# A change to a kernel

A Trainium2 kernel in raw Bass. Each change is traced through the code before it is run; then its result is given, and at the end why.

## The inputs

From the reference program:

~~~python
kernel_name = 'mk_cond_seq_d2_seqx_r4_9a159a'
~~~

The reference program's inputs, by name, type and shape:

~~~text
x: float32 [64, 64, 256]
cond_1024: float32 [64, 256]
mask_BxS_bf0: bool [64, 64]
L0_cond_Wqkv: float32 [256, 768]
L0_cond_Wproj: float32 [256, 256]
L0_cond_bproj: float32 [256]
L0_cond_W1: float32 [256, 1024]
L0_cond_b1: float32 [1024]
L0_cond_W2: float32 [1024, 256]
L0_cond_b2: float32 [256]
L0_cond_g1: float32 [256]
L0_cond_be1: float32 [256]
L0_cond_g2: float32 [256]
L0_cond_be2: float32 [256]
L0_cond_Wada: float32 [256, 1536]
L0_cond_bada: float32 [1536]
L1_cond_w_adaln1: float32 [512, 256]
L1_cond_b_adaln1: float32 [512]
L1_cond_w_adaln2: float32 [512, 256]
L1_cond_b_adaln2: float32 [512]
L1_cond_wq: float32 [256, 256]
L1_cond_bq: float32 [256]
L1_cond_wk: float32 [256, 256]
L1_cond_bk: float32 [256]
L1_cond_wv: float32 [256, 256]
L1_cond_bv: float32 [256]
L1_cond_wo: float32 [256, 256]
L1_cond_bo: float32 [256]
L1_cond_w1: float32 [1024, 256]
L1_cond_b1: float32 [1024]
L1_cond_w2: float32 [256, 1024]
L1_cond_b2: float32 [256]
~~~

## The kernel

This version passes the check below. Parts that the changes do not touch are left out, as marked.

~~~python
from contextlib import ExitStack
import numpy as np
import concourse.bass as bass
from concourse import mybir
F32 = mybir.dt.float32
F32R = mybir.dt.float32r
BF16 = mybir.dt.bfloat16
U8 = mybir.dt.uint8
ALU = mybir.AluOpType
ACT = mybir.ActivationFunctionType
AX = mybir.AxisListType
P = 128
NSEQ, S, D = 64, 64, 256
H, HD = 16, 16
MLP = 1024
BS = 8
NB = NSEQ // BS
BT = BS * S
NT = BT // P
KT = D // P
# ... lines 21 to 27 stand in the diff
MASKED = -1e30
SCALE = HD ** -0.5
COLS = {}
# ... lines 31 to 37 stand in the diff
class Step:
    def __init__(self, attn, mlp, nxt, before_attn=None, before_mlp=None, late=False):
        self.attn, self.mlp, self.nxt = attn, mlp, nxt
# ... lines 41 to 43 left out
def odd_step(i, last=False):
    nxt = (2 * i + 1, 1, i) if last else (2 * i + 1, 0, i + 1)
    return Step((2 * i, 1, i - 1), (2 * i - 1, 0, i), nxt, (0, i), (1, i - 2), late=last)
def schedule(eng, step):
# ... lines 48 to 54 stand in the diff
    step(odd_step(NB - 1, last=True))
    step(Step((2 * NB - 1, 1, NB - 1), (2 * NB - 2, 1, NB - 2), None, (1, NB - 2), (0, NB - 1)))
    step(Step(None, (2 * NB - 1, 1, NB - 1), None, (1, NB - 1), (1, NB - 2)))
def wait(eng, sem, value):
    if isinstance(value, int) and value <= 0:
        return
    eng.wait_ge(sem, value)
def build(nc, a, out):
    with ExitStack() as ctx:
        def sb(name, shape, dt=F32):
            return ctx.enter_context(nc.sbuf_tensor(name, shape, dt))
        def sem(name):
            return ctx.enter_context(nc.semaphore(name))
# ... lines 68 to 73 stand in the diff
        wqkv = [[sb(f"wqkv{l}_{part}", [P, KT, 3 * D], F32R) for part in ("hi", "lo")] for l in range(2)]
        wproj = [[sb(f"wproj{l}_{part}", [P, KT, D], F32R) for part in ("hi", "lo")] for l in range(2)]
        w1 = [[sb(f"w1_{l}_{part}", [P, KT, MLP], F32R) for part in ("hi", "lo")] for l in range(2)]
        w2 = [sb(f"w2_{l}", [P, MC, D]) for l in range(2)]
        mod_mul = sb("mod_mul", [P, 2, 2, KT, NSEQ])
        mod_add = sb("mod_add", [P, 2, 2, KT, NSEQ])
# ... lines 80 to 89 stand in the diff
        xn = sb("xn", [P, NT, D])
        xm = [sb(f"xm_{part}", [P, KT, BT], F32R) for part in ("hi", "lo")]
        gate_bias = sb("gate_bias", [P, 2, D])
        gate_a = sb("gate_a", [P, NT, D])
        stats_a_buf = sb("stats_a", [P, NT, 6])
# ... lines 95 to 103 stand in the diff
        recip = sb("recip", [P, 2, PP, 2])
        attn_n = sb("attn_n", [P, 2, PP, 2, HD])
        attnT = [sb(f"attnT_{part}", [P, KT, BT], F32R) for part in ("hi", "lo")]
# ... lines 107 to 112 stand in the diff
        ve_m = sb("ve_m", [P, NT])
        rstd_m = sb("rstd_m", [P, NT])
# ... lines 115 to 118 left out
        wad1 = probsT[:, :, :].rearrange("p k n -> p (k n)").rearrange("p (k n) -> p k n", k=KT)
# ... lines 120 to 133 left out
        bank_s = [ctx.enter_context(nc.psum_tensor(f"bank_s{i}", [P, 512], F32)) for i in range(2)]
        bank_t = [ctx.enter_context(nc.psum_tensor(f"bank_t{i}", [P, 512], F32)) for i in range(2)]
        bank_o = [ctx.enter_context(nc.psum_tensor(f"bank_o{i}", [P, 512], F32)) for i in range(2)]
        bank_l = [ctx.enter_context(nc.psum_tensor(f"bank_l{i}", [P, 512], F32)) for i in range(2)]
        q_bank, k_bank = (bank_t[0], bank_s[0]), (bank_t[1], bank_s[1])
        v_at = (bank_o[1][:, 0:D], bank_o[1][:, D:2 * D], bank_t[0][:, 0:D], bank_t[1][:, 0:D])
        gate_dram = nc.dram_tensor("gate_table", [2, NSEQ, D], F32, kind="Internal").ap()
        ident_loaded, const_loaded, cond_loaded, cols_loaded = sem("ident_loaded"), sem("const_loaded"), sem("cond_loaded"), sem("cols_loaded")
        bada_loaded = sem("bada_loaded")
        rows_loaded, wada_a_loaded, wada_loaded, wad1_loaded = sem("rows_loaded"), sem("wada_a_loaded"), sem("wada_loaded"), sem("wad1_loaded")
        wqkv_loaded, wproj_loaded, w1_loaded, w2_loaded = sems("wqkv_loaded"), sems("wproj_loaded"), sems("w1_loaded"), sems("w2_loaded")
        zeroed, setup_dve, setup_exp = sem("zeroed"), sem("setup_dve"), sem("setup_exp")
        bk_ready, pool_const = sem("bk_ready"), sem("pool_const")
        silu_ready, mods_done, gates_done, fold_done = sem("silu_ready"), sem("mods_done"), sem("gates_done"), sem("fold_done")
        tables_ready, gates_ready = sem("tables_ready"), sem("gates_ready")
        x_loaded, gate_a_loaded, gate_m_loaded = sem("x_loaded"), sem("gate_a_loaded"), sem("gate_m_loaded")
        pad_loaded, pad_ready = sem("pad_loaded"), sem("pad_ready")
        stored = sem("stored")
        stats_done_a, var_done_a, rstd_done_a, xn_done_a = sem("stats_done_a"), sem("var_done_a"), sem("rstd_done_a"), sem("xn_done_a")
        aggr_done_a = sem("aggr_done_a")
        xnT_done_a, mod_mul_a, mod_add_a = sem("xnT_done_a"), sem("mod_mul_a"), sem("mod_add_a")
        hi_done_a, lo_done_a, hi_done_m, lo_done_m = sem("hi_done_a"), sem("lo_done_a"), sem("hi_done_m"), sem("lo_done_m")
        wproj_hi, wproj_lo = sems("wproj_hi"), sems("wproj_lo")
        wqkv_hi, wqkv_lo, w1_hi, w1_lo = sems("wqkv_hi"), sems("wqkv_lo"), sems("w1_hi"), sems("w1_lo")
# ... lines 158 to 164 stand in the diff
        proj_done = sem("proj_done")
        res_a_ready, attn_out = sems("res_a_ready"), sems("attn_out")
        block1_ready = sem("block1_ready")
        proj_gated = sem("proj_gated")
        proj_read = [proj_gated, attn_out[1]]
        bias_a, bias_m = sem("gated_bias_a"), sem("gated_bias_m")
        stats_done_m, aggr_done_m, var_done_m, rstd_done_m, xn_done_m = sem("stats_done_m"), sem("aggr_done_m"), sem("var_done_m"), sem("rstd_done_m"), sem("xn_done_m")
        xnT_done_m, mod_mul_m, mod_add_m = sem("xnT_done_m"), sem("mod_mul_m"), sem("mod_add_m")
        up_done, gelu_done, down_done = sem("up_done"), sem("gelu_done"), sem("down_done")
        res_m_ready, mlp_out = sems("res_m_ready"), sems("mlp_out")
        down_gated = sem("down_gated")
# ... lines 176 to 179 left out
        def col(name, k=0):
            at = COLS[name][0] + k
            return cols[:, at:at + 1]
# ... lines 183 to 186 left out
        def _(sp):
            def load_x(b):
                sp.dma_start(attn_in(0, b)[:, :, :], x_v[b]).then_inc(x_loaded, 16)
            def load_gate(which, dst, b, loaded):
                for s in range(2):
                    src = gate_v[which, b, s]
                    sp.dma_start(dst[s * S:(s + 1) * S, :, :], src.unsqueeze(0).to_broadcast([S, NT, D])).then_inc(loaded, 8 * 2)
            def load_pad(at):
                sp.dma_start(pad_u8[:, :], a["pad"][bass.ds(at, BT)].unsqueeze(0).to_broadcast([P, BT])).then_inc(pad_loaded, 16)
            def load_stage(stages, name, loaded):
                for k in range(KT):
                    sp.dma_start(stages[k], a[name][k * P:(k + 1) * P, :]).then_inc(loaded, 16)
            wada_v = a["wada"].rearrange("(k p) n -> p k n", p=P)
            sp.dma_start(condT[:, :, :], a["condT"].rearrange("(k p) n -> p k n", p=P)).then_inc(cond_loaded, 16)
            load_x(0)
            sp.dma_start(wada[:, :, 0:2 * D], wada_v[:, :, 0:2 * D]).then_inc(wada_a_loaded, 16)
            sp.dma_start(cols[:, :], a["cols"]).then_inc(cols_loaded, 16)
            sp.dma_start(ident[:, :], a["ident"]).then_inc(ident_loaded, 16)
# ... lines 205 to 210 stand in the diff
            sp.dma_start(wad2, a["wad2"].rearrange("(k p) n -> p k n", p=P)).then_inc(wad1_loaded, 16)
            for l in range(2):
                load_stage(stage_wproj[l], f"wproj{l}", wproj_loaded[l])
                sp.dma_start(w2[l][:, :, :], a[f"w2_{l}"].rearrange("(k p) n -> p k n", p=P)).then_inc(w2_loaded[l], 16)
            sp.wait_ge(mods_done, 2)
            sp.wait_ge(gates_done, 1)
            load_stage(stage_w1[0], "w1_0", w1_loaded[0])
            load_stage(stage_wqkv[1], "wqkv1", wqkv_loaded[1])
            sp.wait_ge(gates_ready, 2)
            sp.dma_start(gate_dram.rearrange("g s d -> s g d"), gates[:, :, :]).then_inc(stored, 16)
            sp.wait_ge(stored, 16)
            load_gate(0, gate_a, 0, gate_a_loaded)
            load_gate(1, gate_m, 0, gate_m_loaded)
            sp.wait_ge(wqkv_lo[0], KT)
            sp.wait_ge(wproj_lo[1], KT)
# ... lines 226 to 229 left out
            def step(st):
# ... lines 231 to 233 left out
                if st.mlp:
                    _, lm, bm = st.mlp
# ... lines 236 to 260 left out
        def _(pe):
            seen = set()
            def first_use(sem_, value=16):
                if sem_.name not in seen:
                    seen.add(sem_.name)
                    pe.wait_ge(sem_, value)
            def norm_transposes(n, xn_done, done, banks, free):
                for part, tiles in enumerate(PARTS):
                    wait(pe, xn_done, NT * n + tiles.stop)
                    for k in range(KT):
                        if part == 0:
                            free(k)
                        for t in tiles:
                            mm = pe.transpose(banks[k][:, t * P:(t + 1) * P], xn[:, t, k * P:(k + 1) * P], ident[:, :])
                        if part == 1:
                            mm.then_inc(done, 1)
            def split_products(out_, lhs, rhs, hi_ready=None, rest_ready=None):
                terms = ((0, 0), (1, 0), (0, 1))
                passes = [(k, w, x) for k in range(KT) for w, x in terms[:2]] + [(k, *terms[2]) for k in range(KT)]
                for i, (k, w, x) in enumerate(passes):
# ... lines 281 to 284 left out
                    mm = pe.matmul(out_, lhs(k, w, x), rhs(k, w, x), start=(i == 0), stop=(i == len(passes) - 1))
                return mm
# ... lines 287 to 293 stand in the diff
                    if m_before[0] is not None:
                        lp, bp = m_before[0]
# ... lines 296 to 298 left out
            def qkv(n, l, st_mlp):
                first_use(wqkv_hi[l], KT)
                first_use(wqkv_lo[l], KT)
                wait(pe, mod_mul_a, KT * (n + 1))
                for j in range(KT):
                    for c, bank in enumerate((q_bank[j], k_bank[j])):
                        at = c * D + j * P
                        split_products(bank[:, :], lambda k, w, x: wqkv[l][w][:, k, at:at + P], lambda k, w, x: xm[x][:, k, :],
                                       *(((hi_done_a, KT * n), (lo_done_a, KT * (n + 1))) if j == c == 0 else ())).then_inc(qk_done, 1)
                if st_mlp:
# ... lines 309 to 334 stand in the diff
                if x < 2:
                    wait(pe, v_act, 8 * n + 6 + 2 * x)
                    wait(pe, v_dve, 8 * n + 6 + 2 * x)
                else:
                    wait(pe, probsT_ready, BS * n + x - 1)
                for i in range(4):
                    mm = pe.transpose(bank_t[x % 2][:, i * P:(i + 1) * P], probs[:, x % 4, i * P:(i + 1) * P], ident[:, :])
                mm.then_inc(probsT_done, 1)
            def pv(n, l, s, before):
                if isinstance(n, int) and n == 0 and s == 0:
                    pe.wait_ge(gates_ready, 2)
                wait(pe, probsT_ready, BS * n + s // 2 * 2 + 2)
                wait(pe, attnT_rest, BS * n + s - 1)
                if s % 2 == 0:
                    if s >= 2:
                        wait(pe, proj_read[l], NT * before[2] + s // 2)
# ... lines 351 to 360 stand in the diff
                first_use(wproj_lo[l], KT)
                wait(pe, attnT_ready, BS * n + 2 * t + 2)
                wait(pe, attnT_rest, BS * n + 2 * t + 1)
                split_products(bank_o[0][:, 0:D], lambda k, w, x: attnT[x][:, k, t * P:(t + 1) * P], lambda k, w, x: wproj[l][w][:, k, :],
                               rest_ready=(attnT_rest, BS * n + 2 * t + 2)).then_inc(proj_done, 1)
            def up(m, l, c):
                first_use(w1_hi[l], KT)
                first_use(w1_lo[l], KT)
                if c == 0:
                    wait(pe, mod_mul_m, KT * (m + 1))
                if c >= 2:
                    wait(pe, gelu_done, MC * m + c - 1)
                split_products(bank_l[c % 2][:, :], lambda k, w, x: w1[l][w][:, k, c * P:(c + 1) * P], lambda k, w, x: xm[x][:, k, :],
                               *(((hi_done_m, KT * m), (lo_done_m, KT * (m + 1))) if c == 0 else ())).then_inc(up_done, 1)
            def down(m, l, b, t, first=0, end=MC, alone=False):
                first_use(w2_loaded[l])
                bank = bank_l[t % 2] if not alone else bank_s[t % 2]
# ... lines 378 to 381 left out
                for c in range(first, end):
                    if alone and t == 0:
                        wait(pe, gelu_done, MC * m + c + 1)
                    mm = pe.matmul(bank[:, 0:D], hid[:, c, t * P:(t + 1) * P], w2[l][:, c, :], start=(c == 0), stop=(c == MC - 1))
                if end == MC:
                    mm.then_inc(down_done, 1)
            def mods(bank, weights, vec):
                for i, w in enumerate(weights):
                    for j in range(KT):
                        for k in range(KT):
                            o0 = (i * KT + j) * NSEQ
                            mm = pe.matmul(bank[:, o0:o0 + NSEQ], w[:, k, j * P:(j + 1) * P], vec[:, k, :], start=(k == 0), stop=(k == KT - 1))
                mm.then_inc(mods_done, 1)
            def mods_m0_and_gates():
# ... lines 396 to 398 left out
                for g, at in enumerate((2, 5)):
                    for k in range(KT):
                        mm = pe.matmul(bank_o[0][0:NSEQ, g * D:(g + 1) * D], siluT[:, k, :], wada[:, k, at * D:(at + 1) * D], start=(k == 0), stop=(k == KT - 1))
                mm.then_inc(gates_done, 1)
            def mods_l1_and_fold():
# ... lines 404 to 408 left out
                for part in range(2):
                    for k in range(KT):
                        mm = pe.matmul(bank_l[0][:, 0:D], bv_wide[:, k, :], wproj[1][part][:, k, :].bitcast(F32), start=(part == k == 0), stop=(part == 1 and k == KT - 1))
                mm.then_inc(fold_done, 1)
# ... lines 413 to 417 left out
            def step(st):
# ... lines 419 to 421 left out
                if st.attn:
                    n, l, b = st.attn
                    before = (*(st.before_attn or (None, None)), b)
# ... lines 425 to 431 stand in the diff
                    transposes_m(m)
                    for c in range(MC):
                        up(m, lm, c)
# ... lines 435 to 441 stand in the diff
                    for c in range(MC // 2):
# ... lines 443 to 463 stand in the diff
                        down(m, lm, bm, 1, 0, 4)
                    elif st.mlp:
                        down(m, lm, bm, 2, 4, 6)
                    for s in (2 * g - 2, 2 * g - 1):
                        attn_transpose(n, s)
                    if st.mlp and g == 1:
                        up(m, lm, 7)
# ... lines 471 to 501 left out
        def _(dve):
# ... lines 503 to 519 left out
            def modulate(n, l, b, norm, banks, xnT_done, mul, add, last=None, soon=False):
                if last:
                    wait(dve, *last)
                def times(k):
                    wait(dve, xnT_done, KT * n + k + 1)
                    src = banks[k][:, :].rearrange("p (s q) -> p s q", q=S)
# ... lines 526 to 558 left out
            def modulate_a(n, l, b, m=None, soon=False):
                modulate(n, l, b, 0, bank_s, xnT_done_a, mod_mul_a, mod_add_a, None if m is None else (lo_done_m, KT * (m + 1)), soon)
# ... lines 561 to 563 left out
                variances(m, part, stats_m, mv_m, ve_m, stats_done_m, aggr_done_m, var_done_m, xn_done_m)
            def normalise_mlp(m, l, b, n):
# ... lines 566 to 581 stand in the diff
                for e, name in enumerate(("even", "odd")):
                    if l == 0:
                        i = dve.tensor_scalar(kpar[:, 1, e, :], k_bank[1][:, :], col(name), None, ALU.mult)
                    else:
                        i = dve.tensor_scalar(kpar[:, 1, e, :], k_bank[1][:, :], col("bk", 1), col(name), ALU.add, ALU.mult)
                    i.then_inc(k_dve, 1)
            def values(n, t):
                wait(dve, v_done, NT * n + max(t + 1, 2))
# ... lines 590 to 628 stand in the diff
                    wait(dve, proj_done, NT * n)
                at = attnT[0][:, :, s * S:(s + 1) * S]
                dve.tensor_tensor(attnT[1][:, :, s * S:(s + 1) * S], bank_o[s % 2][:, OT0:OT0 + P].rearrange("p (k q) -> p k q", k=KT), at.bitcast(F32), ALU.subtract).then_inc(attnT_rest, 1)
            def add_projection(n, l, b, t):
                wait(dve, proj_done, NT * n + t + 1)
                if l == 0:
                    wait(dve, gate_a_loaded, 32 * (b + 1))
                    dve.tensor_tensor(gated_a[:, t % 2, :], bank_o[0][:, 0:D], gate_a[:, t, :], ALU.mult).then_inc(proj_gated, 1)
                    wait(dve, proj_gated, NT * b + t + 1)
                    src = gated_a[:, t % 2, :]
                else:
                    src = bank_o[0][:, 0:D]
                wait(dve, res_a_ready[l], NT * b + t + 1)
                if isinstance(n, int) and n == 1:
                    dve.tensor_tensor(src, src, attn_in(l, b)[:, t, :], ALU.add).then_inc(block1_ready, 1)
# ... lines 644 to 655 left out
            def add_down(m, l, b, t, banks=bank_l):
                wait(dve, down_done, NT * m + t + 1)
                if l == 0:
# ... lines 659 to 661 left out
                    src = gated_m[:, t % 2, :]
# ... lines 663 to 666 left out
                else:
                    src = banks[t % 2][:, 0:D]
# ... lines 669 to 679 left out
            for i, name in enumerate(("bada_sc_a", "bada_sc_m", "sc1_1", "sc2_1")):
                at = COLS[name][0]
# ... lines 682 to 702 left out
            def tables_l1_and_fold():
                dve.wait_ge(mods_done, 3)
                for norm, sh in enumerate(("sh1_1", "sh2_1")):
                    for k in range(KT):
                        sc_ps = bank_l[1][:, (2 * norm * KT + k) * NSEQ:(2 * norm * KT + k + 1) * NSEQ]
                        sh_ps = bank_l[1][:, ((2 * norm + 1) * KT + k) * NSEQ:((2 * norm + 1) * KT + k + 1) * NSEQ]
                        dve.tensor_scalar(mod_mul[:, 1, norm, k, :], sc_ps, col1[:, 4 + 2 * norm + k:5 + 2 * norm + k], None, ALU.add)
                        i = dve.tensor_scalar(mod_add[:, 1, norm, k, :], sh_ps, col(sh, k), None, ALU.add)
# ... lines 711 to 713 left out
                dve.tensor_tensor(row("bproj_1"), bank_l[0][:, 0:D], row("bproj_1"), ALU.add).then_inc(tables_ready, 1)
            dve.wait_ge(setup_dve, 6)
            dve.wait_ge(mods_done, 1)
            table_l0(0, "g1", "be1", "bada_sh_a")
            dve.wait_ge(tables_ready, 1)
# ... lines 719 to 725 stand in the diff
                    m, lm, bm = st.mlp
                if not st.attn:
                    normalise_mlp(m, lm, bm, m)
                    modulate(m, lm, bm, 1, bank_l, xnT_done_m, mod_mul_m, mod_add_m, soon=True)
                    rest(m, hi_done_m, lo_done_m)
                    for t in range(NT):
# ... lines 732 to 741 stand in the diff
                if st.mlp:
                    modulate(m, lm, bm, 1, bank_l, xnT_done_m, mod_mul_m, mod_add_m, (lo_done_a, KT * (n + 1)))
                for t in range(NT):
                    if st.mlp and t == 1:
                        rest(m, hi_done_m, lo_done_m)
# ... lines 747 to 754 stand in the diff
                def finish_mlp_tile(t):
                    add_down(m, lm, bm, t)
# ... lines 757 to 763 left out
                def finish_tiles(t):
                    for s in (2 * t, 2 * t + 1):
                        rest_attnT(n, s)
                    if t == 2 and st.nxt and not st.late:
                        normalise_a(*st.nxt, m if st.mlp else -1, (1,))
                    if t == 2 and st.nxt and st.nxt[1] == 1:
                        pad_mask(st.nxt[0], st.nxt[2])
                    if t == 3 and st.nxt and not st.late:
                        rest(st.nxt[0], hi_done_a, lo_done_a, (1,))
                    if st.mlp and t == 1:
                        finish_mlp_tile(0)
                    if t == 3 and st.late:
                        variances_a(st.nxt[0], 0)
                    if t == 3:
                        variances_m(n, 0)
                    add_projection(n, l, b, t)
                    if not both_l0:
                        tile_stats_m(n, l, b, t)
                    if t == 3 and st.late:
                        normalise_a(*st.nxt, m, (0,))
                    elif t == 3:
                        variances_m(n, 1)
# ... lines 786 to 806 stand in the diff
                divide(n, 7)
                if st.nxt and not st.late:
                    rest(st.nxt[0], hi_done_a, lo_done_a, (0,))
                finish_tiles(3)
# ... lines 811 to 814 left out
                    rest(st.nxt[0], hi_done_a, lo_done_a)
# ... lines 816 to 828 stand in the diff
                    bias = 0.0 if l == 0 else bk_par[:, e:e + 1]
                    act.activation(kpar[:, 0, e, :], k_bank[0][:, :], ACT.Identity, bias=bias, scale=col(name)).then_inc(k_act, 1)
            def values(n, t):
                wait(act, v_done, NT * n + max(t + 1, 2))
# ... lines 833 to 840 stand in the diff
            def read_probsT(n, s):
                wait(act, probsT_done, BS * n + s + 1)
                wait(act, pv_done, BS * n + s // 2 * 2)
                act.activation(probsT[:, s % 2, :], bank_t[s % 2][:, :], ACT.Copy).then_inc(probsT_ready, 1)
            def read_attnT(n, s):
                wait(act, attn_nT_done, BS * n + s + 1)
                if s == 0:
                    wait(act, proj_done, NT * n)
                act.activation(attnT[0][:, :, s * S:(s + 1) * S], bank_o[s % 2][:, OT0:OT0 + P].rearrange("p (k q) -> p k q", k=KT), ACT.Copy).then_inc(attnT_ready, 1)
# ... lines 850 to 852 left out
            def gelu(m, l, c):
                wait(act, up_done, MC * m + c + 1)
                if c == 0 and isinstance(m, int) and m == 0:
                    act.wait_ge(w1_lo[0], KT)
                    act.wait_ge(wqkv_lo[1], KT)
                    act.wait_ge(w1_lo[1], KT)
                elif c == 0:
                    wait(act, down_done, NT * m)
                act.activation(hid[:, c, :], bank_l[c % 2][:, :], ACT.Gelu, bias=col(f"b1_{l}", c)).then_inc(gelu_done, 1)
            def modulated_hi(n, add, hi, read=None):
                if read:
                    wait(act, *read)
                for k in range(KT):
                    wait(act, add, KT * n + k + 1)
                    act.activation(xm[0][:, k, :], tmp_mod[:, k, :], ACT.Copy).then_inc(hi, 1)
            def weights_hi(stages, w, loaded, hi):
                act.wait_ge(loaded, 16 * KT)
                for k in range(KT):
                    act.activation(w[0][:, k, :], stages[k], ACT.Copy).then_inc(hi, 1)
            act.wait_ge(cond_loaded, 16)
            act.activation(siluT[:, :, :], condT[:, :, :], ACT.Exp, scale=-1.0).then_inc(setup_exp, 1)
# ... lines 874 to 883 stand in the diff
                if not st.attn:
                    load_gelu()
                    modulated_hi(m, mod_add_m, hi_done_m)
                    for c in range(MC):
# ... lines 888 to 896 stand in the diff
                    for i in (1, 0):
                        weights_hi(stage_wproj[i], wproj[i], wproj_loaded[i], wproj_hi[i])
                if st.mlp:
                    modulated_hi(m, mod_add_m, hi_done_m, (v_done, NT * (n + 1)))
                    load_gelu()
                    for c in range(MC // 2):
                        gelu(m, lm, c)
# ... lines 904 to 916 stand in the diff
                        gelu(m, lm, 7)
# ... lines 918 to 933 left out
        def _(pool):
            def rstd(n, part, ve, out_, var, xn_done, done):
                at = slice(PARTS[part].start, PARTS[part].stop)
# ... lines 937 to 943 left out
            def residual(l, b, kind, xn_done, count):
                x, gate, loaded, ready, gated, bias = ((attn_in(l, b), gate_a, gate_a_loaded, res_a_ready, bias_a, row(f"bproj_{l}")) if kind == "a" else
# ... lines 946 to 949 left out
                for t in range(NT):
                    if l == 0:
                        pool.tensor_tensor(gate_bias[:, t % 2, :], gate[:, t, :], bias, ALU.mult).then_inc(gated, 1)
                        wait(pool, gated, NT * b + t + 1)
                    pool.tensor_tensor(x[:, t, :], x[:, t, :], gate_bias[:, t % 2, :] if l == 0 else bias, ALU.add).then_inc(ready[l], 1)
            def weights_rest(stages, w, hi, lo):
                for k in range(KT):
# ... lines 957 to 972 stand in the diff
            def step(st):
                if st.mlp:
                    m, lm, bm = st.mlp
# ... lines 976 to 996 left out
def by_pair_parity(w):
    w = np.asarray(w)
    return w.reshape(PP, 2, 2 * HD, -1).transpose(1, 0, 2, 3).reshape(w.shape)
def kernel(**inputs):
    import concourse.bacc as bacc
    from concourse.bass_utils import run_bass_kernel_spmd
    v = {k: np.asarray(x) for k, x in inputs.items()}
    L0 = {k[8:]: x for k, x in v.items() if k.startswith("L0_cond_")}
# ... lines 1005 to 1010 stand in the diff
        "bada_sc_a": bada[1], "bada_sh_a": bada[0], "bada_sc_m": bada[4], "bada_sh_m": bada[3], "b1_0": L0["b1"],
# ... lines 1012 to 1017 stand in the diff
    arrays = {
        "x": v["x"].reshape(NSEQ * S, D),
        "pad": v["mask_BxS_bf0"].reshape(-1),
        "condT": v["cond_1024"].T,
# ... lines 1022 to 1028 stand in the diff
        "wqkv0": L0["Wqkv"], "wqkv1": np.concatenate([L1["wq"].T, L1["wk"].T, L1["wv"].T], axis=1),
        "wproj0": by_pair_parity(L0["Wproj"]), "wproj1": by_pair_parity(L1["wo"].T),
# ... lines 1031 to 1033 left out
    arrays = {k_: np.ascontiguousarray(x) for k_, x in arrays.items()}
    nc = bacc.Bacc("TRN2", target_bir_lowering=False, num_devices=1)
    aps = {k_: nc.dram_tensor(f"in_{k_}", x.shape, mybir.dt.from_np(x.dtype), kind="ExternalInput").ap() for k_, x in arrays.items()}
# ... lines 1037 to 1040 left out
~~~

## The check

Each version is built for the chip and then run in the instruction-level simulator with its race detector on. The run must end, and the outputs must be finite and agree with the reference within bounds. A version can fail by a data race, a semaphore race, a deadlock, NaN or inf, wrong values, a read of memory that it has not written, or a refusal by the build. The simulator fills memory that was never written with NaN and refuses most reads of bytes that still belong to an earlier tile.

## Change 1, to the kernel above

~~~diff
--- before.py
+++ after.py
@@ -21,7 +21,7 @@
 MC = MLP // P
 PAIRS = P // (2 * HD)
 PP = H // 4
-VW = 4 * HD + 2
+VW = 2 * HD + 2
 OT0 = 384
 PARTS = (range(0, NT - 1), range(NT - 1, NT))
 EPS = 1e-5
@@ -31,7 +31,7 @@
 for _name, _n in (("g1", 2), ("be1", 2), ("g2", 2), ("be2", 2), ("bada_sc_a", 2), ("bada_sh_a", 2),
                   ("bada_sc_m", 2), ("bada_sh_m", 2), ("b1_0", 8), ("sc1_1", 2), ("sh1_1", 2),
                   ("sc2_1", 2), ("sh2_1", 2), ("bq", 2), ("bk", 2), ("bv", 2), ("b1_1", 8),
-                  ("even", 1), ("odd", 1)):
+                  ("even", 1), ("odd", 1), ("pair0", 1), ("pair1", 1)):
     COLS[_name] = (sum(n for _, n in COLS.values()), _n)
 NCOLS = sum(n for _, n in COLS.values())
 ROWS = ("bproj_0", "bproj_1", "b2_0", "b2_1")
@@ -48,7 +48,7 @@
     step(Step((0, 0, 0), None, (1, 0, 1)))
     step(Step((1, 0, 1), (0, 0, 0), (2, 1, 0), (0, 0), None, late=True))
     step(Step((2, 1, 0), (1, 0, 1), (3, 0, 2), (0, 1), (0, 0)))
-    with eng.Fori(2, NB - 1) as i:
+    for i in range(2, NB - 1):
         step(even_step(i))
         step(odd_step(i))
     step(even_step(NB - 1))
@@ -68,6 +68,7 @@
         def sems(name):
             return [sem(f"{name}_l0"), sem(f"{name}_l1")]
         ident = sb("ident", [P, P])
+        ident_bf = sb("ident_bf", [P, P], BF16)
         causal = sb("causal", [P, S], BF16)
         cols = sb("cols", [P, NCOLS])
         rows = sb("rows", [P, len(ROWS), D])
@@ -80,10 +81,10 @@
         carrier = sb("carrier", [P, 1])
         gelu_carrier = sb("gelu_carrier", [P, 1])
         bk_par = sb("bk_par", [P, 2])
+        bq_par = sb("bq_par", [P, 2])
         half_neg = sb("half_neg", [P, NT])
         condT = sb("condT", [P, KT, NSEQ])
         siluT = sb("siluT", [P, KT, NSEQ])
-        table_tmp = sb("table_tmp", [P, KT, NSEQ])
         col1 = sb("col1", [P, 8])
         x_in = [sb("x_in", [P, NT, D]), sb("x_mid", [P, NT, D])]
         x_attn = [sb(f"x_attn{l}", [P, NT, D]) for l in range(2)]
@@ -95,9 +96,9 @@
         mv_a = sb("mv_a", [P, NT, 2])
         ve_a = sb("ve_a", [P, NT])
         rstd_a = sb("rstd_a", [P, NT])
-        qexp = sb("qexp", [P, KT, BS, 2, S])
+        qsel = sb("qsel", [P, KT, BS, 2, S])
         kpar = sb("kpar", [P, KT, 2, BT])
-        vals = sb("vals", [P, BS, PP, VW])
+        vals = sb("vals", [P, BS, PP, 2, VW])
         probs = sb("probs", [P, 4, H // 2 * S])
         probsT = sb("probsT", [P, 2, H // 2 * S])
         row_max = sb("row_max", [P, 2, H // 2])
@@ -107,6 +108,7 @@
         gated_a = sb("gated_a", [P, 2, D])
         pad_u8 = sb("pad_u8", [P, BT], U8)
         pad_bf = sb("pad_bf", [P, BT], BF16)
+        table_tmp = pad_bf[:, 0:2 * KT * NSEQ].bitcast(F32).rearrange("p (k n) -> p k n", k=KT)
         gate_m = sb("gate_m", [P, NT, D])
         stats_m = sb("stats_m", [P, NT, 6])
         mv_m = sb("mv_m", [P, NT, 2])
@@ -158,7 +160,7 @@
         qk_done, v_done = sem("qk_done"), sem("v_done")
         q_act, q_dve, k_act, k_dve = sem("q_by_act"), sem("q_by_dve"), sem("k_by_act"), sem("k_by_dve")
         v_act, v_dve = sem("v_by_act"), sem("v_by_dve")
-        scores_done, masked, max_done, shifted, probs_ready = sem("scores_done"), sem("masked"), sem("max_done"), sem("shifted"), sem("probs_ready")
+        scores_done, max_done, shifted, probs_ready = sem("scores_done"), sem("max_done"), sem("shifted"), sem("probs_ready")
         probsT_done, probsT_ready, pv_done, recip_done = sem("probsT_done"), sem("probsT_ready"), sem("pv_done"), sem("recip_done")
         attn_n_ready, attn_nT_done, attnT_ready = sem("attn_n_ready"), sem("attn_nT_done"), sem("attnT_ready")
         attnT_rest = sem("attnT_rest")
@@ -205,6 +207,7 @@
             load_stage(stage_wqkv[0], "wqkv0", wqkv_loaded[0])
             sp.dma_start(wada[:, :, 2 * D:], wada_v[:, :, 2 * D:]).then_inc(wada_loaded, 16)
             sp.dma_start(causal[:, :], a["causal"]).then_inc(const_loaded, 16)
+            sp.dma_start(ident_bf[:, :], a["ident_bf"]).then_inc(const_loaded, 16)
             sp.dma_start(rows[:, :, :], a["rows"].unsqueeze(0).to_broadcast([P, len(ROWS), D])).then_inc(rows_loaded, 16)
             sp.dma_start(bada_gates, a["bada_gates"].unsqueeze(0).to_broadcast([NSEQ, 2, D])).then_inc(bada_loaded, 16)
             sp.dma_start(wad1, a["wad1"].rearrange("(k p) n -> p k n", p=P)).then_inc(wad1_loaded, 16)
@@ -287,7 +290,7 @@
             def transposes_a(n, after_step=None):
                 def free(k):
                     if after_step is not None:
-                        wait(pe, masked, BS * after_step + 7 + k)
+                        wait(pe, shifted, BS * after_step + 7 + k)
                 norm_transposes(n, xn_done_a, xnT_done_a, bank_s, free)
             def transposes_m(m):
                 def free(k):
@@ -309,26 +312,36 @@
                     transposes_m(st_mlp[0])
                 for t in range(NT):
                     if t == 2:
-                        wait(pe, q_act, 6 * n + 3)
-                        wait(pe, q_dve, 2 * n + 1)
+                        wait(pe, q_act, 2 * n + 2)
                     if t == 3:
                         wait(pe, k_act, 2 * n + 2)
                     split_products(v_at[t], lambda k, w, x: xm[x][:, k, t * P:(t + 1) * P], lambda k, w, x: wqkv[l][w][:, k, 2 * D:3 * D]).then_inc(v_done, 1)
-            def scores(n, g):
+            def scores(n, l, b, g):
                 if g == 0:
-                    wait(pe, q_act, 6 * n + 6)
+                    wait(pe, q_act, 2 * n + 2)
                     wait(pe, q_dve, 2 * n + 2)
                     wait(pe, k_act, 2 * n + 2)
                     wait(pe, k_dve, 2 * n + 2)
+                    if l == 1:
+                        wait(pe, pad_ready, b + 1)
+                    else:
+                        first_use(const_loaded, 32)
                 else:
-                    wait(pe, masked, BS * n + 2 * g)
+                    wait(pe, shifted, BS * n + 2 * g)
+                if l == 0:
+                    mask = causal[:, :].unsqueeze(1).to_broadcast([P, H // 2, S])
+                else:
+                    mask = pad_bf[:, g * P:(g + 1) * P].rearrange("p (s k) -> p s k", s=2).unsqueeze(2).to_broadcast([P, 2, H // 4, S])
+                for u in range(2):
+                    dst = bank_s[u][:, :].rearrange("p (x k) -> p x k", k=S) if l == 0 else bank_s[u][:, :].rearrange("p (s x k) -> p s x k", s=2, k=S)
+                    pe.matmul(dst, ident_bf[:, :], mask, start=True, stop=False)
                 for s in (2 * g, 2 * g + 1):
                     for j in range(KT):
                         for u in range(2):
-                            r, at = slice(u * S, (u + 1) * S), (s % 2 * KT + j) * P
-                            mm = pe.matmul(bank_s[u][:, at:at + P].rearrange("p (e k) -> p e k", e=2), qexp[r, j, s, :, :].rearrange("p a q -> p (a q)"),
-                                           kpar[r, j, :, s * S:(s + 1) * S], start=True, stop=True)
-                            if s % 2 and j == KT - 1:
+                            r, at, last = slice(u * S, (u + 1) * S), (s % 2 * KT + j) * P, s % 2 == 1 and j == KT - 1
+                            mm = pe.matmul(bank_s[u][:, at:at + P].rearrange("p (e k) -> p e k", e=2), qsel[r, j, s, :, :].rearrange("p a q -> p (a q)"),
+                                           kpar[r, j, :, s * S:(s + 1) * S], start=False, stop=last)
+                            if last:
                                 mm.then_inc(scores_done, 1)
             def probs_transposes(n, x):
                 wait(pe, probs_ready, BS * n + x + 1)
@@ -351,10 +364,11 @@
                     elif before[0] is not None:
                         wait(pe, proj_read[before[0]], NT * (before[1] + 1))
                 for pp in range(PP):
-                    mm = pe.matmul(bank_o[s % 2][:, pp * VW:(pp + 1) * VW], probsT[:, pp % 2, (s % 2 * KT + pp // 2) * P:(s % 2 * KT + pp // 2 + 1) * P], vals[:, s, pp, :], start=True, stop=True)
+                    for a in range(2):
+                        mm = pe.matmul(bank_o[s % 2][a * S:(a + 1) * S, pp * VW:(pp + 1) * VW], probsT[:, pp % 2, (s % 2 * KT + pp // 2) * P + a * S:(s % 2 * KT + pp // 2) * P + (a + 1) * S], vals[:, s, pp, a, :], start=True, stop=True)
                 mm.then_inc(pv_done, 1)
             def attn_transpose(n, s):
-                wait(pe, attn_n_ready, 16 * n + 2 * s + 2)
+                wait(pe, attn_n_ready, BS * n + s + 1)
                 pe.transpose(bank_o[s % 2][:, OT0:OT0 + P], attn_n[:, s % 2, :, :, :].rearrange("p a e d -> p (a e d)"), ident[:, :]).then_inc(attn_nT_done, 1)
             def project(n, l, t):
                 first_use(wproj_hi[l], KT)
@@ -425,7 +439,7 @@
                     qkv(n, l, st.mlp)
                     if isinstance(n, int) and n == 0:
                         mods_m0_and_gates()
-                        pe.wait_ge(zeroed, 4)
+                        pe.wait_ge(zeroed, 3)
                 if st.mlp:
                     m, lm, bm = st.mlp
                 if not st.attn:
@@ -435,7 +449,7 @@
                     for t in range(NT):
                         down(m, lm, bm, t, alone=True)
                     return
-                scores(n, 0)
+                scores(n, l, b, 0)
                 if isinstance(n, int) and n == 0:
                     mods_l1_and_fold()
                 if st.mlp:
@@ -443,21 +457,19 @@
                         up(m, lm, c)
                 for g in range(1, BS // 2):
                     if g == 1:
-                        scores(n, 1)
-                    if st.mlp and g == 1:
-                        up(m, lm, 4)
-                    if st.mlp and g > 1:
-                        scores(n, g)
-                    for s in (2 * g - 2, 2 * g - 1):
-                        probs_transposes(n, s)
+                        scores(n, l, b, 1)
+                        if st.mlp:
+                            up(m, lm, 4)
+                    for x in (2 * g - 2, 2 * g - 1):
+                        probs_transposes(n, x)
+                    if g < 3:
+                        scores(n, l, b, g + 1)
                     if st.mlp and g == 1:
                         up(m, lm, 5)
                     elif st.mlp:
                         down(m, lm, bm, 0 if g == 2 else 2, 0, MC if g == 2 else 4)
                     for s in (2 * g - 2, 2 * g - 1):
                         pv(n, l, s, before)
-                    if g < 3 and not st.mlp:
-                        scores(n, g + 1)
                     if st.mlp and g == 1:
                         up(m, lm, 6)
                     elif st.mlp and g == 2:
@@ -566,16 +578,14 @@
                 wait(dve, xnT_done_a, KT * (n + 1))
                 for part in range(2):
                     normalise(m, part, attn_to(l, b), mv_m, rstd_m, rstd_done_m, xn_done_m)
-            def queries(n, l, j):
-                wait(dve, qk_done, 4 * n + 2 * j + 1)
+            def queries(n, l):
+                wait(dve, qk_done, 4 * n + 3)
                 wait(dve, scores_done, BS * n)
-                for pr in (3,):
-                    r = slice(32 * pr, 32 * pr + 32)
-                    dst, src = qexp[r, j, :, pr % 2, :], q_bank[j][r, :].rearrange("p (s q) -> p s q", q=S)
+                for x, name in enumerate(("pair0", "pair1")):
                     if l == 0:
-                        i = dve.tensor_copy(dst, src)
+                        i = dve.tensor_scalar(qsel[:, 1, :, x, :], q_bank[1][:, :].rearrange("p (s q) -> p s q", q=S), col(name), None, ALU.mult)
                     else:
-                        i = dve.tensor_scalar(dst, src, cols[r, COLS["bq"][0] + j:COLS["bq"][0] + j + 1], None, ALU.add)
+                        i = dve.tensor_scalar(qsel[:, 1, :, x, :], q_bank[1][:, :].rearrange("p (s q) -> p s q", q=S), col("bq", 1), col(name), ALU.add, ALU.mult)
                     i.then_inc(q_dve, 1)
             def keys(n, l):
                 wait(dve, qk_done, 4 * n + 4)
@@ -590,39 +600,27 @@
                 wait(dve, pv_done, BS * n)
                 src = v_at[t][S:2 * S, :].rearrange("p (a b e d) -> p a b e d", a=PP, b=2, e=2)
                 for e in range(2):
-                    dst = vals[e * S:(e + 1) * S, 2 * t + 1, :, 0:4 * HD].rearrange("p a (b e d) -> p a b e d", b=2, e=2)
-                    dve.tensor_copy(dst[:, :, :, e, :], src[:, :, :, e, :]).then_inc(v_dve, 1)
+                    dst = vals[e * S:(e + 1) * S, 2 * t + 1, :, :, e * HD:(e + 1) * HD]
+                    dve.tensor_copy(dst, src[:, :, :, e, :]).then_inc(v_dve, 1)
             def pad_mask(n, b):
                 wait(dve, pad_loaded, 16 * (b + 1))
-                wait(dve, masked, BS * n)
+                wait(dve, scores_done, BS * n)
                 dve.tensor_scalar(pad_bf[:, :], pad_u8[:, :], MASKED, None, ALU.mult).then_inc(pad_ready, 1)
-            def shift(n, l, b, s):
-                at = probs[:, s % 4, :].rearrange("p (g k) -> p g k", k=S)
-                if l == 1 and s == 0:
-                    wait(dve, pad_ready, b + 1)
-                wait(dve, scores_done, BS * n + s + 1)
-                wait(dve, probsT_done, BS * n + s - 3)
-                if l == 0:
-                    dst, src = at, bank_s[s % 2][:, :].rearrange("p (g k) -> p g k", k=S)
-                    mask = causal[:, :].unsqueeze(1).to_broadcast([P, H // 2, S])
-                else:
-                    dst, src = (x.rearrange("p (s g k) -> p s g k", s=2, k=S) for x in (probs[:, s % 4, :], bank_s[s % 2][:, :]))
-                    mask = pad_bf[:, s // 2 * P:(s // 2 + 1) * P].rearrange("p (s k) -> p s k", s=2).unsqueeze(2).to_broadcast([P, 2, H // 4, S])
-                dve.tensor_tensor(dst, src, mask, ALU.add).then_inc(masked, 1)
-                wait(dve, masked, BS * n + s + 1)
-                dve.tensor_reduce(row_max[:, s % 2, :], at, AX.X, ALU.max).then_inc(max_done, 1)
-                wait(dve, max_done, BS * n + s + 1)
-                dve.tensor_tensor(at, at, row_max[:, s % 2, :].unsqueeze(2).to_broadcast([P, H // 2, S]), ALU.subtract).then_inc(shifted, 1)
+            def shift(n, x):
+                at, src = (y.rearrange("p (g k) -> p g k", k=S) for y in (probs[:, x % 4, :], bank_s[x % 2][:, :]))
+                wait(dve, scores_done, BS * n + x + 1)
+                dve.tensor_reduce(row_max[:, x % 2, :], src, AX.X, ALU.max).then_inc(max_done, 1)
+                wait(dve, max_done, BS * n + x + 1)
+                wait(dve, probsT_done, BS * n + x - 3)
+                dve.tensor_tensor(at, src, row_max[:, x % 2, :].unsqueeze(2).to_broadcast([P, H // 2, S]), ALU.subtract).then_inc(shifted, 1)
             def divide(n, s):
                 bank = bank_o[s % 2][:, 0:PP * VW].rearrange("p (a w) -> p a w", a=PP)
                 wait(dve, pv_done, BS * n + s + 1)
-                dve.reciprocal(recip[:, s % 2, :, :], bank[:, :, 4 * HD:4 * HD + 2]).then_inc(recip_done, 1)
+                dve.reciprocal(recip[:, s % 2, :, :], bank[:, :, 2 * HD:2 * HD + 2]).then_inc(recip_done, 1)
                 wait(dve, recip_done, BS * n + s + 1)
                 wait(dve, attn_nT_done, BS * n + s - 1)
-                for b in range(2):
-                    r = slice(b * S, (b + 1) * S)
-                    src = bank[r, :, b * 2 * HD:(b + 1) * 2 * HD].rearrange("p a (e d) -> p a e d", e=2)
-                    dve.tensor_tensor(attn_n[r, s % 2, :, :, :], src, recip[r, s % 2, :, :].unsqueeze(3).to_broadcast([S, PP, 2, HD]), ALU.mult).then_inc(attn_n_ready, 1)
+                src = bank[:, :, 0:2 * HD].rearrange("p a (e d) -> p a e d", e=2)
+                dve.tensor_tensor(attn_n[:, s % 2, :, :, :], src, recip[:, s % 2, :, :].unsqueeze(3).to_broadcast([P, PP, 2, HD]), ALU.mult).then_inc(attn_n_ready, 1)
             def rest_attnT(n, s):
                 wait(dve, attnT_ready, BS * n + s + 1)
                 if s == 0:
@@ -719,7 +717,7 @@
             modulate_a(0, 0, 0, soon=True)
             dve.wait_ge(const_loaded, 16)
             rest(0, hi_done_a, lo_done_a)
-            dve.wait_ge(zeroed, 4)
+            dve.wait_ge(zeroed, 3)
             def step(st):
                 m = None
                 if st.mlp:
@@ -732,10 +730,9 @@
                         add_down(m, lm, bm, t, bank_s)
                     return
                 n, l, b = st.attn
-                queries(n, l, 0)
                 if st.mlp:
                     normalise_mlp(m, lm, bm, n)
-                queries(n, l, 1)
+                queries(n, l)
                 keys(n, l)
                 if isinstance(n, int) and n == 1:
                     dve.wait_ge(tables_ready, 4)
@@ -747,8 +744,8 @@
                     values(n, t)
                 if isinstance(n, int) and n == 0:
                     table_m0_and_gates()
-                shift(n, l, b, 0)
-                shift(n, l, b, 1)
+                shift(n, 0)
+                shift(n, 1)
                 if isinstance(n, int) and n == 0:
                     tables_l1_and_fold()
                 both_l0 = st.mlp and lm == l == 0
@@ -786,21 +783,19 @@
                     if st.mlp and t > 0:
                         finish_mlp_tile(t)
                 for g in range(1, BS // 2):
-                    if g == 1 or st.mlp:
-                        shift(n, l, b, 2 * g)
-                        shift(n, l, b, 2 * g + 1)
+                    if g == 1:
+                        shift(n, 2)
+                        shift(n, 3)
+                    if g < 3:
+                        shift(n, 2 * g + 2)
+                        shift(n, 2 * g + 3)
                     divide(n, 2 * g - 2)
                     divide(n, 2 * g - 1)
-                    if g < 3 and not st.mlp:
-                        shift(n, l, b, 2 * g + 2)
-                        finish_tiles(g - 1)
-                        shift(n, l, b, 2 * g + 3)
                     if g == 2 and st.nxt and not st.late:
                         stats_a(*st.nxt)
                     if g == 3 and st.nxt and not st.late:
                         normalise_a(*st.nxt, m if st.mlp else -1, (0,))
-                    if g == 3 or st.mlp:
-                        finish_tiles(g - 1)
+                    finish_tiles(g - 1)
                 if st.nxt and not st.late:
                     modulate_a(*st.nxt, m)
                 divide(n, 6)
@@ -816,13 +811,12 @@
             schedule(dve, step)
         @block.scalar
         def _(act):
-            def queries(n, l, j):
-                wait(act, qk_done, 4 * n + 2 * j + 1)
+            def queries(n, l):
+                wait(act, qk_done, 4 * n + 1)
                 wait(act, scores_done, BS * n)
-                for pr in (0, 1, 2):
-                    r = slice(32 * pr, 32 * pr + 32)
-                    bias = 0.0 if l == 0 else cols[r, COLS["bq"][0] + j:COLS["bq"][0] + j + 1]
-                    act.activation(qexp[r, j, :, pr % 2, :], q_bank[j][r, :].rearrange("p (s q) -> p s q", q=S), ACT.Identity, bias=bias).then_inc(q_act, 1)
+                for x, name in enumerate(("pair0", "pair1")):
+                    bias = 0.0 if l == 0 else bq_par[:, x:x + 1]
+                    act.activation(qsel[:, 0, :, x, :], q_bank[0][:, :].rearrange("p (s q) -> p s q", q=S), ACT.Identity, bias=bias, scale=col(name)).then_inc(q_act, 1)
             def keys(n, l):
                 wait(act, qk_done, 4 * n + 2)
                 for e, name in enumerate(("even", "odd")):
@@ -833,8 +827,8 @@
                 wait(act, pv_done, BS * n)
                 src = v_at[t][0:S, :].rearrange("p (a b e d) -> p a b e d", a=PP, b=2, e=2)
                 for e in range(2):
-                    dst = vals[e * S:(e + 1) * S, 2 * t, :, 0:4 * HD].rearrange("p a (b e d) -> p a b e d", b=2, e=2)
-                    act.activation(dst[:, :, :, e, :], src[:, :, :, e, :], ACT.Copy).then_inc(v_act, 1)
+                    dst = vals[e * S:(e + 1) * S, 2 * t, :, :, e * HD:(e + 1) * HD]
+                    act.activation(dst, src[:, :, :, e, :], ACT.Copy).then_inc(v_act, 1)
             def exps(n, s):
                 wait(act, shifted, BS * n + s + 1)
                 act.activation(probs[:, s % 4, :], probs[:, s % 4, :], ACT.Exp, scale=SCALE).then_inc(probs_ready, 1)
@@ -874,10 +868,12 @@
             act.wait_ge(cols_loaded, 16)
             for e, name in enumerate(("even", "odd")):
                 act.activation(bk_par[:, e:e + 1], col("bk"), ACT.Identity, scale=col(name)).then_inc(bk_ready, 1)
+            for x, name in enumerate(("pair0", "pair1")):
+                act.activation(bq_par[:, x:x + 1], col("bq"), ACT.Identity, scale=col(name)).then_inc(bk_ready, 1)
             weights_hi(stage_wqkv[0], wqkv[0], wqkv_loaded[0], wqkv_hi[0])
             modulated_hi(0, mod_add_a, hi_done_a)
-            act.wait_ge(bk_ready, 2)
-            act.wait_ge(zeroed, 4)
+            act.wait_ge(bk_ready, 4)
+            act.wait_ge(zeroed, 3)
             def step(st):
                 if st.mlp:
                     m, lm, bm = st.mlp
@@ -888,9 +884,8 @@
                         gelu(m, lm, c)
                     return
                 n, l, b = st.attn
-                queries(n, l, 0)
+                queries(n, l)
                 keys(n, l)
-                queries(n, l, 1)
                 for t in range(NT):
                     values(n, t)
                 if isinstance(n, int) and n == 0:
@@ -904,13 +899,21 @@
                 exps(n, 0)
                 exps(n, 1)
                 for g in range(1, BS // 2):
+                    if g == 1:
+                        exps(n, 2)
+                        if st.mlp:
+                            gelu(m, lm, 4)
                     read_probsT(n, 2 * g - 2)
                     read_probsT(n, 2 * g - 1)
-                    exps(n, 2 * g)
-                    exps(n, 2 * g + 1)
+                    if g == 1:
+                        exps(n, 3)
+                        if st.mlp:
+                            gelu(m, lm, 5)
+                    if g < 3:
+                        exps(n, 2 * g + 2)
+                        exps(n, 2 * g + 3)
                     if st.mlp and g == 1:
-                        for c in (4, 5, 6):
-                            gelu(m, lm, c)
+                        gelu(m, lm, 6)
                     read_attnT(n, 2 * g - 2)
                     read_attnT(n, 2 * g - 1)
                     if st.mlp and g == 1:
@@ -957,16 +960,16 @@
                     pool.wait_ge(hi, k + 1)
                     pool.tensor_tensor(w[1][:, k, :], stages[k], w[0][:, k, :].bitcast(F32), ALU.subtract).then_inc(lo, 1)
             pool.memset(half_neg[:, :], -0.5).then_inc(pool_const, 1)
-            pool.memset(vals[:, :, :, :], 0.0).then_inc(zeroed, 1)
+            pool.memset(vals[:, :, :, :, :], 0.0).then_inc(zeroed, 1)
             pool.wait_ge(pool_const, 1)
             for part in range(2):
                 rstd_attn(0, part)
             weights_rest(stage_wqkv[0], wqkv[0], wqkv_hi[0], wqkv_lo[0])
-            pool.memset(qexp[:, :, :, :, :], 0.0).then_inc(zeroed, 1)
-            pool.wait_ge(zeroed, 2)
+            pool.wait_ge(zeroed, 1)
+            pool.wait_ge(wqkv_lo[0], KT)
             for e in range(2):
-                pool.memset(vals[e * S:(e + 1) * S, :, :, 4 * HD + e:4 * HD + e + 1], 1.0).then_inc(zeroed, 1)
-            pool.wait_ge(zeroed, 4)
+                pool.memset(vals[e * S:(e + 1) * S, :, :, :, 2 * HD + e:2 * HD + e + 1], 1.0).then_inc(zeroed, 1)
+            pool.wait_ge(zeroed, 3)
             for l in (1, 0):
                 weights_rest(stage_wproj[l], wproj[l], wproj_hi[l], wproj_lo[l])
             pool.wait_ge(rows_loaded, 16)
@@ -1005,6 +1008,7 @@
     L1 = {k[8:]: x for k, x in v.items() if k.startswith("L1_cond_")}
     f32 = np.float32
     even = (np.arange(P) // HD % 2 == 0).astype(f32)
+    pair0 = (np.arange(P) // (2 * HD) % 2 == 0).astype(f32)
     bada, ad1, ad2 = L0["bada"].reshape(6, D), L1["b_adaln1"].reshape(2, D), L1["b_adaln2"].reshape(2, D)
     vectors = {
         "g1": L0["g1"], "be1": L0["be1"], "g2": L0["g2"], "be2": L0["be2"],
@@ -1012,6 +1016,7 @@
         "sc1_1": ad1[0], "sh1_1": ad1[1], "sc2_1": ad2[0], "sh2_1": ad2[1],
         "bq": L1["bq"], "bk": L1["bk"], "bv": by_pair_parity(L1["bv"]), "b1_1": L1["b1"],
         "even": even, "odd": np.where(even > 0, f32(0), f32(1)),
+        "pair0": pair0, "pair1": np.where(pair0 > 0, f32(0), f32(1)),
     }
     bf16 = mybir.dt.np(BF16)
     q, k = np.arange(P)[:, None] % S, np.arange(S)[None, :]
@@ -1022,7 +1027,7 @@
         "cols": np.concatenate([layer_columns(vectors[name]) for name in COLS], axis=1),
         "rows": np.stack([L0["bproj"], L1["bo"], L0["b2"], L1["b2"]]),
         "bada_gates": np.stack([bada[2], bada[5]]),
-        "ident": np.eye(P, dtype=f32),
+        "ident": np.eye(P, dtype=f32), "ident_bf": np.eye(P).astype(bf16),
         "causal": np.where(k <= q, 0.0, MASKED).astype(bf16),
         "wada": L0["Wada"],
         "wad1": L1["w_adaln1"].T, "wad2": L1["w_adaln2"].T,
~~~

### Trace

1. Inventory, in diff order.
- `VW` goes from 66 to 34. COLS gains `pair0` and `pair1`.
- `Fori` becomes a Python `for`.
- `ident_bf` and `bq_par` are added. `table_tmp` becomes a view of `pad_bf`. `qexp` becomes `qsel`, and `vals` gains a pair axis.
- Semaphore `masked` is removed. A second DMA increments `const_loaded`.
- `transposes_a` waits on `shifted`. The V products wait on `q_act` at 2n+2.
- `scores` first puts the mask into `bank_s` by a matmul.
- `pv` writes 64-partition halves of `bank_o`. `attn_n_ready` counts one per s.
- `zeroed` totals 3. The PE, DVE and ACT orders around `shift`, `exps` and `gelu` change.
- DVE and ACT get new `queries` and `values`. Pool drops the `qexp` memset.
- The host adds `pair0`, `pair1` and `ident_bf`.

2. Space. `vals` goes from 8·4·66·4 = 8448 to 8·4·2·34·4 = 8704 bytes. `ident_bf` adds 256, `bq_par` and `cols` add 8 each, and `table_tmp` frees 512. Net growth is about 16 bytes. The total cannot be formed from the printed lines.

3. `table_tmp`: 2·KT·NSEQ = 256 bf16 = 128 fp32 = KT·NSEQ, so the shape fits. Can `pad_mask` overwrite it too early? The first `pad_mask` runs in step 1, whose `nxt` is (2, 1, 0), after `dve.wait_ge(tables_ready, 4)`. The tables are finished by then.

4. The unrolled loop gives i = 2..6, with n = 3..14 as ints. The tests for n of 0 or 1 never hold there, and `wait` accepts ints.

5. Queries. `qk_done` runs q0, k0, q1, k1. ACT waits 4n+1 and reads `q_bank[0]` = `bank_t[0]`. DVE waits 4n+3 and reads `bank_s[0]`. Each makes 2 increments per n, matching `2 * n + 2`. All 128 rows of `qsel` are written, so the dropped memset is not needed. Block pr = p//32 keeps only column a = pr%2, which is what `pair0`/`pair1` select. The ACT bias `bq_par` is bq·pair, and DVE computes (q+bq)·pair. The two agree.
   V at t=2 rewrites `bank_t[0]`, read now only by ACT, so the `q_act` wait covers it. `bank_s` reads are closed by the `q_dve` and `k_dve` waits in `scores`.

6. Mask matmul. `ident_bf` is [128,128] bf16 and the moving operand is 512 columns: 8·64 in layer 0, 2·4·64 in layer 1. The bank layout is s, j, e, k, so the s blocks are 256 wide and the layer-1 mask lines up. Does start=True clear too much? It comes first in each bank over all four quadrants, and the eight score matmuls (four per bank) use start=False, so they add, as the Trainium skill's PSUM page states. Each bank's `last` matmul increments `scores_done`, u=0 first, which suits `BS * n + x + 1`.
   Row tiles: within a group bank u takes only rows u·64..u·64+63, plus the full-array mask. The skill page's collision concerns different row tiles of one mode; a full-array write followed by a half-array write is not that case, and the page has matmuls complete in program order.

7. Does a mask write meet a DVE reader? `scores(g)` waits `shifted` at 8n+2g, so both `bank_s` readers of the previous group have finished. `transposes_a` waits 8·after+7+k, the last readers of bank k. `pad_bf` is now read by PE, and `pad_mask` waits `scores_done` at BS·n, past every mask matmul of the previous step. At n=15, b=7 that is 120, all of step 14, and PE then waits `pad_ready` at 8.

8. `row_max` slot reuse: the reduce for x=2 follows the subtract of x=0. Between them `wait(dve, max_done, ...+2)` was met by a reduce issued after that subtract on a strict FIFO engine. The `probs` slot for x=4 waits `probsT_done` at 8n+1, the reader of x=0.

9. Deadlock, first trip with an MLP. PE: scores 1, up 4, probsT 0 and 1, scores 2, up 5, pv 0 and 1, up 6, attn transposes. DVE: shift 2, 3, 4, 5, divide 0 and 1. ACT: exps 2, gelu 4, read 0 and 1, exps 3, gelu 5, exps 4 and 5, gelu 6.
   - Scores 2 needs `shifted` 4, from shift 3, which needs only scores 1.
   - Shift 5 needs `probsT_done` 2, issued before scores 2.
   - up 6 needs gelu 4, and pv 0 needs read 1. Both come earlier.
   Second trip: shift 6 and 7 need scores 3, after probsT 2 and 3, which need exps 2 and 3 and reads from the first trip. Third trip: probsT 4 and 5 need exps 4 and 5, already issued. No cycle in the printed part; the calls to `project` are left out.

10. `pv`. Columns a·64.. of `probsT` are the queries of pair a. The output starts at partition 0 or 64 with N=34. The last column is 136, below OT0=384. `vals[:, s, pp, a, :]` holds even-head values in rows 0..63, odd-head values in rows 64..127, and ones at 32+e. `divide` reads 32:34 and increments once per s, matching `BS * n + s + 1`. The local `a` shadows the input dict only inside `pv`.

11. `zeroed`: 1 + 2 memsets = 3 everywhere. `bk_ready`: 2 + 2 = 4. The Pool ones wait for `zeroed` 1, which orders them after the zeros. The added `wqkv_lo[0]` wait orders Pool's memsets of ones after the stage readers.

12. `const_loaded`. SP now issues back to back `causal ... .then_inc(const_loaded, 16)` and `ident_bf ... .then_inc(const_loaded, 16)`, with no wait between. PE waits `first_use(const_loaded, 32)`, the full sum. But the unchanged setup line `dve.wait_ge(const_loaded, 16)` still stands. With one DMA, 16 was the total. Now 16 is an intermediate value of two transfers in flight together. Can different increments meet it? The skill's DMA page says completion is not FIFO per issuing engine, and that two DMAs in flight sharing a semaphore can fill each other's count. So the causal load, the identity load or a mixture can release DVE. Does any wait close it? SP waits for nothing between the two, and DVE's earlier waits, on `setup_dve`, `mods_done` and `tables_ready` among others, do not depend on either transfer.

13. Does harm to data follow? DVE no longer reads `causal`; `shift` reads only the bank and PE reads the mask after 32. Values stay right, and the wait is a leftover. The fault is in the semaphore itself, and a race detector judges that apart from the data. Elsewhere the printed loads are waited on at full sums: `16 * KT`, `32 * (b + 1)`.

14. Weighing. Arithmetic, banks, counts and order hold in the printed lines. The one open place is the partial wait of 16 on a semaphore shared by two unordered DMAs, met in setup before the first step. The forecast is a semaphore race. The doubt is whether the detector orders two transfers of one queue. If it does, the version should pass, its riskiest access being the PE read of `pad_bf`, closed by `wait(pe, pad_ready, b + 1)`.

Verdict before the run: it fails with a semaphore race (chance of passing: 36 in 100).

### Result

The version failed with a semaphore race.

~~~text
SemaphoreRace: DVE (I-6791) waits for semaphore $101 const_loaded >= 16, which can be met by SP (I-60) (incremented it to 16) and also by SP (I-61) (incremented it to 32): on hardware the wait may pass after either.
~~~

## Trying a fix

Step 12 found it: SP (I-60) and SP (I-61) are the unordered `causal` and `ident_bf` loads. Either can bring `const_loaded` to the 16 of DVE (I-6791), `dve.wait_ge(const_loaded, 16)`. The wait must ask for 32. No other printed wait on a shared DMA semaphore repeats the slip.

~~~diff
--- before.py
+++ after.py
@@ -716,5 +716,5 @@
             dve.wait_ge(tables_ready, 1)
             modulate_a(0, 0, 0, soon=True)
-            dve.wait_ge(const_loaded, 16)
+            dve.wait_ge(const_loaded, 32)
             rest(0, hi_done_a, lo_done_a)
             dve.wait_ge(zeroed, 3)
~~~

At 32 both increments are needed, so no subset or order of the two loads can release DVE, and PE already asks for the same sum. Both loads precede the first printed SP wait and do not depend on DVE, so a deadlock is unlikely. No space is added. The remaining risk is a second fault behind the first, in the reordered `scores`, `shift` and `exps`, or a partial wait in a left-out line, such as one on `wad1_loaded`. Chance of passing: 86 in 100.

The patched version passed the check.

The run confirms that 32 closes the semaphore race and that no second fault or deadlock lay behind it in the simulator; the patched version was not run on a chip. The patch cures the fault but adds more order than needed: DVE reads neither `causal` nor `ident_bf` in the printed lines, yet waits for both transfers before `rest(0, hi_done_a, lo_done_a)`. It gives up that possible overlap and no part of the change. "The wait must ask for 32" was too strict: by the printed lines the wait could also have been removed, or `ident_bf` could have had a semaphore of its own.

## Why change 1 failed

A wait for part of the sum of two unordered DMAs does not say which one has landed. The Trainium skill's DMA page supports this: completion is not FIFO per issuing engine, and two DMAs in flight on one semaphore can fill each other's count. Before the change, `causal` was the only printed increment of the semaphore, so 16 was its full total. By the printed code, a chip would release DVE at an uncertain moment with no data harmed (not run).

The trace in hindsight. Step 12 decided it, and step 13 rightly found that no data depends on the wait. Two steps contain a false number. Step 4 says "n = 3..14 as ints"; `range(2, NB - 1)` gives i = 2..6, and `odd_step(6)` has n = 12, so the loop covers n = 3..12, with 13 and 14 in the calls after it. Step 10 says "The last column is 136"; the slices end at 4·34 = 136, so the last column is 135, still below 384. The result settles step 14's doubt: the checker does not order these two DMAs of one queue. Step 9 left the calls to `project` open. The patched version passed, which bears out that no deadlock lies there.

To carry over. When a second DMA is added to an existing semaphore, check every wait on that semaphore on every engine, including waits whose data reader has moved to another engine. Unless the engine's earlier waits already show that enough has landed, a wait for less than the new total of such DMAs is safe only if the increments that it does not count are ordered after the wait, or after the increments that it counts.
